# A change to a kernel

A Trainium2 kernel in raw Bass. Each change is traced through the code before it is run; then its result is given, and at the end why.

## The inputs

From the reference program:

~~~python
kernel_name = 'mk_gnn_ffn_d2_gnn_r32_b5c84f'
~~~

The reference program's inputs, by name, type and shape:

~~~text
x: float32 [10000, 512]
src: int32 [5000]
dst: int32 [5000]
edge_type_2: int32 [5000]
edge_weight1: float32 [5000, 1]
L0_gnn_basis1: float32 [30, 512, 512]
L0_gnn_att1: float32 [2, 30]
L0_gnn_gate_w1: float32 [2, 512, 1]
L0_gnn_root1: float32 [512, 512]
L0_gnn_bias1: float32 [512]
L0_gnn_basis2: float32 [30, 512, 512]
L0_gnn_att2: float32 [2, 30]
L0_gnn_gate_w2: float32 [2, 512, 1]
L0_gnn_root2: float32 [512, 512]
L0_gnn_bias2: float32 [512]
L0_ffn_gate_w: float32 [512, 16]
L0_ffn_w1: float32 [16, 512, 64]
L0_ffn_b1: float32 [16, 64]
L0_ffn_w2: float32 [16, 64, 512]
L0_ffn_b2: float32 [16, 512]
L0_ffn_sw1: float32 [512, 64]
L0_ffn_sb1: float32 [64]
L0_ffn_sw2: float32 [64, 512]
L0_ffn_sb2: float32 [512]
L1_gnn_eps: float32 [4]
L1_gnn_We: float32 [4, 1, 512]
L1_gnn_be: float32 [4, 512]
L1_gnn_W1: float32 [4, 512, 512]
L1_gnn_b1: float32 [4, 512]
L1_gnn_gamma: float32 [4, 512]
L1_gnn_beta: float32 [4, 512]
L1_gnn_W2: float32 [4, 512, 512]
L1_gnn_b2: float32 [4, 512]
L1_ffn_w_up: float32 [64, 512]
L1_ffn_w_down: float32 [512, 64]
~~~

## The kernel

This version passes the check below. Parts that the changes do not touch are left out, as marked.

~~~python
import concourse.bass as bass
from concourse import mybir
from concourse.alu_op_type import AluOpType as ALU
from contextlib import ExitStack, contextmanager
F32, F32R, BF16 = mybir.dt.float32, mybir.dt.float32r, mybir.dt.bfloat16
I32, U32 = mybir.dt.int32, mybir.dt.uint32
ACT = mybir.ActivationFunctionType
AX = mybir.AxisListType
P = 128
N, D, E = 10000, 512, 5000
KC = D // P
RELATIONS, BASES = 2, 30
EXPERTS, HID = 16, 64
CAP = 625
LAYERS = 4
GROUP = 256
TILES = GROUP // P
NG = -(-N // GROUP)
REST = N - (NG - 1) * GROUP
ET = -(-E // P)
EP = ET * P
# ... lines 22 to 27 stand in the diff
QT = 4
QGROUPS = LTILES // QT
NO_ROW = float(1 << 20)
def wait(eng, sem, value):
    if not isinstance(value, int) or value > 0:
        eng.wait_ge(sem, value)
def pipeline(eng, stages, count=NG, short_last=True, ways=2):
    deepest = max(lag for lag, _ in stages)
    first = deepest + ways
# ... lines 37 to 51 left out
def static_pipeline(stages, count):
    for r in range(count + max(lag for lag, _ in stages)):
        for lag, step in stages:
            if 0 <= r - lag < count:
                step(r - lag)
# ... lines 57 to 59 left out
        eng.nop(nofuse=True)
# ... lines 61 to 64 left out
def rows(dram, g, last):
    if last:
        return dram[g * GROUP:g * GROUP + REST, :].rearrange("(t p) d -> p t d", t=1)
    return dram[bass.ds(g * GROUP, GROUP), :].rearrange("(t p) d -> p t d", p=P)
def part(tile, last):
    return tile[0:REST, 0:1, :] if last else tile[:, :, :]
class Core:
    BANK, INDEXED = 56, 10
    def __init__(self, nc):
        self.nc = nc
        self.sems = [nc.alloc_semaphore(name=f"phase_sem{i}") for i in range(self.BANK)]
# ... lines 76 to 78 left out
    def span(names, sems):
        first = sems[names[0]].num
# ... lines 81 to 92 left out
            def sbuf(n, shape, dt=F32):
                return memory.enter_context(self.nc.sbuf_tensor(f"{name}_{n}", shape, dt))
# ... lines 95 to 108 left out
def row_stats(eng, s, g, x, bn, mv, last, negated=None):
# ... lines 110 to 121 left out
    eng.tensor_scalar(mv[0:n, 0:k, 1], mv[0:n, 0:k, 1], EPS, None, ALU.add).then_inc(s["var"], 1)
# ... lines 123 to 126 left out
    eng.tensor_tensor(rs[0:n, 0:k], mv[0:n, 0:k, 1], half[0:n, 0:k], ALU.pow).then_inc(s["rstd"], 1)
# ... lines 128 to 136 left out
EDGE_ROWS, LAST = 64 + ET, 64
# ... lines 138 to 153 left out
        self.table = [nc.dram_tensor(f"edge_table{k}", (EP, 4), F32).ap() for k in range(KEYS)]
# ... lines 155 to 163 left out
PARTS = ("hi", "lo")
# ... lines 165 to 174 left out
    W = 4
# ... lines 176 to 185 left out
        hl = sbuf("hl", [P, KEYS, 2, ET])
# ... lines 187 to 201 left out
        shift = sbuf("shift", [ET, EDGE_ROWS])
# ... lines 203 to 212 left out
        bn = [sbuf(f"bn{q}", [P, TILES, 6]) for q in range(W)]
        mv = [sbuf(f"mv{q}", [P, TILES, 2]) for q in range(W)]
        rs, ng, nb = ([sbuf(f"{n}{q}", [P, TILES]) for q in range(W)] for n in ("rs", "ng", "nb"))
        ld, st = [s[f"ld{q}"] for q in range(W)], [s[f"st{q}"] for q in range(2)]
# ... lines 217 to 240 left out
        last = lambda g: g == NG - 1
# ... lines 242 to 263 left out
                    eng.tensor_tensor(nb[q][0:n, 0:k], ng[q][0:n, 0:k], rs[q][0:n, 0:k], ALU.mult).then_inc(s["nb"], 1)
# ... lines 265 to 282 left out
                def load(g):
                    q = g % W
                    if g == W - 1:
                        eng.wait_ge(s["zdone"], 16)
                    wait(eng, s["norm"], g - W + 1)
                    eng.dma_start(part(x[q], last(g)), rows(rows_in, g, last(g))).then_inc(ld[q], 16)
# ... lines 289 to 559 left out
        def sbuf(n, shape, dt=F32):
            return nc.alloc_sbuf_tensor(f"cst_{n}", shape, dt)
        self.half = sbuf("half", [P, KC])
        self.ident = sbuf("ident", [P, P])
# ... lines 564 to 567 left out
        self.before = early_sbuf("before", [P, P])
        self.after = early_sbuf("after", [P, P])
# ... lines 570 to 582 left out
class Split:
    def __init__(self, s, raw, value, hi, lo):
        self.s, self.raw, self.value, self.hi, self.lo = s, raw, value, hi, lo
    def load(self, eng):
        eng.dma_start(self.raw[:, :, :], self.value).then_inc(self.s["w"], 16)
    def high(self, eng):
        eng.wait_ge(self.s["w"], 16)
        eng.activation(self.hi[:, :, :], self.raw[:, :, :], ACT.Copy).then_inc(self.s["whi"], 1)
    def low(self, eng):
        eng.wait_ge(self.s["whi"], 1)
        eng.tensor_tensor(self.lo[:, :, :], self.raw[:, :, :], self.hi[:, :, :].bitcast(F32), ALU.subtract).then_inc(self.s["wlo"], 1)
# ... lines 594 to 596 left out
    eng.matmul(out, a_hi, b_hi, start=start, stop=False)
    eng.matmul(out, a_lo, b_hi, start=False, stop=False)
    return eng.matmul(out, a_hi, b_lo, start=False, stop=stop)
def relation_phase(core, cst, ed, table, gate_w, weights, bias, root):
    nc = core.nc
    W = 4
# ... lines 603 to 622 left out
        split = Split(s, sbuf("root_raw", [P, KC, D]), *root)
# ... lines 624 to 630 left out
        ga, st = [s[f"swg{q}"] for q in range(W)], [s[f"st{q}"] for q in range(W)]
# ... lines 632 to 683 left out
                    eng.tensor_tensor(xl[q][:, :], x[q][:, :], xh[q][:, :].bitcast(F32), ALU.subtract).then_inc(s["lo"], 1)
# ... lines 685 to 702 left out
                def low(t, h, q, last):
                    eng.wait_ge(s["pth"], t + 1)
                    eng.tensor_tensor(ptl[q % 2][:, :, :, :], A[q % 2][:, :, :, :], pth[q % 2][:, :, :, :].bitcast(F32),
                                      ALU.subtract).then_inc(s["ptl"], 1)
# ... lines 707 to 726 left out
                def high(t, h, q, last):
                    eng.wait_ge(s["A"], t + 1)
                    wait(eng, s["B"], t - 1)
                    eng.activation(pth[q % 2][:, :, :, :], A[q % 2][:, :, :, :], ACT.Copy).then_inc(s["pth"], 1)
# ... lines 731 to 754 left out
def root_phase(core, cst, ed, rows_in, root, half, rows_out, skip=None, normed=None, attr=None, fetch=None):
    nc = core.nc
    fin = skip is not None
    R, S = 4, 3
# ... lines 759 to 762 left out
        xin = [sbuf(f"xin{q}", [P, TILES, D]) for q in range(R)]
        agg = [sbuf(f"agg{q}", [P, TILES, D]) for q in range(R)]
# ... lines 765 to 768 left out
        nrm = [sbuf(f"nrm{q}", [P, TILES, D]) for q in range(S)] if fin else None
        bn, mv = [sbuf(f"bn{q}", [P, TILES, 6]) for q in range(S)], [sbuf(f"mv{q}", [P, TILES, 2]) for q in range(S)]
        rs, ng, nb = ([sbuf(f"{n}{q}", [P, TILES]) for q in range(S)] for n in ("rs", "ng", "nb"))
        T = [psum(f"T{q}", [P, KC, GROUP]) for q in range(2)]
        O = [psum(f"O{q}", [P, TILES, D]) for q in range(2)]
        ld, lx = [s[f"ld{q}"] for q in range(R)], [s[f"lx{q}"] for q in range(R)]
# ... lines 775 to 781 left out
        st, sn = [s[f"st{q}"] for q in range(S)], [s[f"sn{q}"] for q in range(S)]
        last = lambda g: g == NG - 1
# ... lines 784 to 787 left out
                def load(g):
                    q = g % R
                    wait(eng, s["T"], g - R + 1)
                    eng.dma_start(part(xin[q], last(g)), rows(rows_in, g, last(g))).then_inc(ld[q], 16)
                    if fetch and g == NG // 2:
                        load_weights(eng, *fetch, s["wld"])
                    if fin:
                        wait(eng, s["y"], g - R + 1)
                        eng.dma_start(part(skp[q], last(g)), rows(skip, g, last(g))).then_inc(lx[q], 16)
# ... lines 797 to 845 left out
                    eng.tensor_tensor(nb[q][0:n, 0:k], ng[q][0:n, 0:k], rs[q][0:n, 0:k], ALU.mult).then_inc(s["nb"], 1)
# ... lines 847 to 849 left out
                def high(g):
                    split_hi(eng, s, g, g % 2, last(g), T, xh)
# ... lines 852 to 874 left out
                def low(g):
                    split_lo(eng, s, g, g % 2, last(g), T, xh, xl)
# ... lines 877 to 897 left out
                        eng.tensor_copy(a_hi[j][:, :], a_in[j][:, :]).then_inc(s["at"], 1)
# ... lines 899 to 918 left out
    eng.tensor_tensor(xl[q][:, :, 0:w], T[q][:, :, 0:w], xh[q][:, :, 0:w].bitcast(F32), ALU.subtract).then_inc(s["lo"], 1)
# ... lines 920 to 923 left out
SL = CAP // TPE
ST = EXPERTS * TPE
BLOCK = 125
NB = N // BLOCK
# ... lines 928 to 932 left out
    M = HID + EXPERTS
    W = 4
# ... lines 935 to 942 left out
        xin, rsd, y = (ring(n, [P, TILES, D], ways=W) for n in ("xin", "rsd", "y"))
# ... lines 944 to 953 left out
        T = [psum(f"T{t}", [P, KC, P]) for t in range(TILES)]
# ... lines 955 to 958 left out
        ld, lr, st = ([s[f"{n}{q}"] for q in range(W)] for n in ("ld", "lr", "st"))
        last = lambda g: g == NG - 1
# ... lines 961 to 979 left out
                def load(g):
                    wait(eng, s["T"], turned(g - W) if g >= W else 0)
                    eng.dma_start(part(xin[g % W], last(g)), rows(rows_in, g, last(g))).then_inc(ld[g % W], 16)
# ... lines 983 to 1041 left out
                def high(g):
                    q = g % 2
                    wait(eng, s["hm"], g - 1)
                    for t, n in tiles(g):
                        eng.wait_ge(s["T"], turned(g - 1) + t + 1 if g else t + 1)
                        eng.activation(xh[q][:, :, t * P:t * P + n], T[t][:, :, 0:n], ACT.Copy).then_inc(s["hi"], 1)
                    if g == 0:
                        eng.wait_ge(s["w"], 80)
                        eng.activation(w1h[:, :, :], w1r[:, :, :], ACT.Copy)
                        eng.activation(w2h[:, :], w2r[:, :], ACT.Copy).then_inc(s["whi"], 1)
# ... lines 1052 to 1082 left out
                def low(g):
                    q = g % 2
                    for t, n in tiles(g):
                        ts = slice(t * P, t * P + n)
                        eng.wait_ge(s["hi"], turned(g - 1) + t + 1 if g else t + 1)
                        eng.tensor_tensor(xl[q][:, :, ts], T[t][:, :, 0:n], xh[q][:, :, ts].bitcast(F32), ALU.subtract).then_inc(s["lo"], 1)
                    if g == 0:
                        eng.wait_ge(s["whi"], 1)
                        eng.tensor_tensor(w1l[:, :, :], w1r[:, :, :], w1h[:, :, :].bitcast(F32), ALU.subtract)
                        eng.tensor_tensor(w2l[:, :], w2r[:, :], w2h[:, :].bitcast(F32), ALU.subtract).then_inc(s["wlo"], 1)
# ... lines 1093 to 1147 left out
        before = sbuf("before", [P, 1])
        last = sbuf("last", [P, LINE // BLOCK])
# ... lines 1150 to 1211 left out
                eng.tensor_tensor_scan(scan[:, :], eq[:, :], eq[:, :], 0.0, ALU.add, ALU.bypass).then_inc(s["sc"], 1)
# ... lines 1213 to 1233 left out
def routed_phase(core, cst, rows_in, w1, b1, w2, b2, table, ends, routed):
    nc = core.nc
    R = 3
    K = HID + 1
    WIDE = 2 * BLOCK + 1
    HALF = SL * TPE // 2 + 2 - SL * TPE // 2 % 2
    names = ("w0 w1 whi wlo tab0 tab ends io base first hot look line cnt tok T hi lo hm act gh gl one O ev swg0 swg1 swg2 sws")
    with core.phase("routed", names) as (s, sbuf, psum):
# ... lines 1242 to 1260 left out
        T = [psum(f"T{j}", [P, KC, P]) for j in range(2)]
# ... lines 1262 to 1268 left out
        with nc.Block() as block:
# ... lines 1270 to 1307 left out
            def _(eng):
# ... lines 1309 to 1316 left out
                def turn_and_down(r):
                    e, f = r - 2, r - 3
                    for i in span:
# ... lines 1320 to 1326 left out
                        if 0 <= f < EXPERTS:
# ... lines 1328 to 1330 left out
                            cols = slice(i * SL, (i + 1) * SL)
                            three(eng, O[n % 2][:, :], gh_f[:, cols], gl_f[:, cols], w2h[q][:, :], w2l[q][:, :], True, True).then_inc(s["O"], 1)
                def up(e):
# ... lines 1334 to 1337 left out
                    for b in range(2):
                        cols = slice(b * HALF, (b + 1) * HALF)
# ... lines 1340 to 1353 left out
            def _(eng):
# ... lines 1355 to 1366 left out
                def high(e):
                    wait(eng, s["hm"], e - 1)
                    for i in span:
                        n = e * TPE + i
                        eng.wait_ge(s["T"], n + 1)
                        eng.activation(xh[e % 2][:, :, i * SL:(i + 1) * SL], T[n % 2][:, :, 0:SL], ACT.Copy).then_inc(s["hi"], 1)
# ... lines 1373 to 1386 left out
            def _(eng):
# ... lines 1388 to 1407 left out
                    eng.tensor_tensor(w1l[q][:, :, :], w1r[q][:, :, :], w1h[q][:, :, :].bitcast(F32), ALU.subtract).then_inc(s["wlo"], 1)
                    eng.wait_ge(s["whi"], e * 2 + 2)
                    eng.tensor_tensor(w2l[q][:, :], w2r[q][:, :], w2h[q][:, :].bitcast(F32), ALU.subtract).then_inc(s["wlo"], 1)
                def low_and_weigh(r):
                    e, f = r - 2, r - 3
                    for i in span:
                        if 0 <= e < EXPERTS:
                            n = e * TPE + i
                            cols = slice(i * SL, (i + 1) * SL)
# ... lines 1417 to 1423 left out
                            eng.tensor_scalar(res[i][f % 2][:, :], O[n % 2][:, :], score[:, n:n + 1], None, ALU.mult).then_inc(s["ev"], 1)
# ... lines 1425 to 1444 left out
def layer_of(a, layer):
    v = a[bass.ds(layer, 1)]
    names = " ".join("abc"[:len(a.shape) - 1])
    return v.rearrange(f"one {names} -> (one {names.split()[0]}) {' '.join(names.split()[1:])}")
def message_phase(core, ed, table, layer, weight, ident, half, normal):
    nc = core.nc
# ... lines 1451 to 1463 stand in the diff
        x = [sbuf(f"x{q}", [P, D]) for q in range(R)]
        z = [sbuf(f"z{q}", [P, D]) for q in range(2)]
# ... lines 1466 to 1469 left out
        bn, mv = sbuf("bn", [P, ET, 6]), sbuf("mv", [P, ET, 2])
        rs, nb = sbuf("rs", [P, ET]), sbuf("nb", [P, ET])
# ... lines 1472 to 1474 left out
        ga, st = [s[f"swg{q}"] for q in range(R)], [s[f"st{q}"] for q in range(W)]
# ... lines 1476 to 1481 left out
        with nc.Block() as block:
            @block.sync
            def _(eng):
                eng.dma_start(attr_terms.ap().bitcast(F32), layer_of(ed.attr_rows, layer)).then_inc(s["terms"], 16)
# ... lines 1486 to 1490 left out
                split.load(eng)
                eng.wait_ge(s["zero"], 1)
                def store(t):
                    eng.wait_ge(s["res"], t + 1)
# ... lines 1495 to 1502 stand in the diff
                def gather(t):
                    if t >= R:
                        wait_sum(eng, t - R)
                    eng.indirect_dma_start(x[t % R][:, :], None, table,
                                           bass.IndirectOffsetOnAxis(ap=ed.partner[1][:, t:t + 1], axis=0)).then_inc(ga[t % R], 16)
                def rstd(t):
                    eng.wait_ge(s["var"], t + 1)
                    eng.tensor_tensor(rs[:, t:t + 1], mv[:, t, 1:2], half[:, 0:1], ALU.pow).then_inc(s["rstd"], 1)
                static_pipeline([(0, gather)] + ([(3, rstd)] if normal else []), ET)
            @block.vector
            def _(eng):
                def stats(t):
                    eng.wait_ge(ga[t % R], (t // R + 1) * 16)
                    eng.bn_stats(bn[:, t, :], x[t % R][:, :]).then_inc(s["bn"], 1)
                    eng.wait_ge(s["bn"], t + 1)
                    eng.bn_aggr(mv[:, t, :], bn[:, t, :]).then_inc(s["aggr"], 1)
                    eng.wait_ge(s["aggr"], t + 1)
                    eng.tensor_scalar(mv[:, t, 1:2], mv[:, t, 1:2], EPS, None, ALU.add).then_inc(s["var"], 1)
                def shift(t):
                    eng.wait_ge(s["rstd"], t + 1)
                    eng.scalar_tensor_tensor(nb[:, t:t + 1], mv[:, t, 0:1], -1.0, rs[:, t:t + 1], ALU.mult, ALU.mult).then_inc(s["nb"], 1)
# ... lines 1524 to 1531 left out
                def low(t):
                    eng.wait_ge(s["mh"], t + 1)
                    wait(eng, s["B"], t - W + 1)
# ... lines 1535 to 1545 stand in the diff
            def _(eng):
                def norm(t):
                    eng.wait_ge(s["nb"], t + 1)
                    eng.activation(x[t % R][:, :], x[t % R][:, :], ACT.Identity, bias=nb[:, t:t + 1], scale=rs[:, t:t + 1]).then_inc(s["nx"], 1)
                def high(t):
                    wait_sum(eng, t)
                    wait(eng, s["B"], t - W + 1)
                    eng.activation(mh[t % W][:, :], sum_of(t)[:, :], ACT.Relu).then_inc(s["mh"], 1)
                def result(t):
# ... lines 1555 to 1565 stand in the diff
                    if t == XR:
                        eng.wait_ge(s["more"], 16)
# ... lines 1568 to 1576 left out
                    if normal:
                        eng.wait_ge(s["nx"], t + 1)
                    else:
                        eng.wait_ge(ga[t % R], (t // R + 1) * 16)
                    eng.matmul(X[t % XR][:, :], ident[:, :], x[t % R][:, :], start=False, stop=True).then_inc(s["X"], 1)
# ... lines 1582 to 1590 left out
                static_pipeline([(0, attr), (2, sums)], ET)
                for q in range(W):
                    eng.wait_ge(st[q], 32 * (ET // W))
# ... lines 1594 to 1607 stand in the diff
        xh = [sbuf(f"xh{q}", [P, KC, GROUP], F32R) for q in range(2)]
        xl = [sbuf(f"xl{q}", [P, KC, GROUP], F32R) for q in range(2)]
        T = [psum(f"T{q}", [P, KC, GROUP]) for q in range(2)]
        O = [psum(f"O{q}", [P, KC, GROUP]) for q in range(2)]
        ld, ga = (s["ld0"], s["ld1"]), [s[f"swg{i}"] for i in range(R)]
        last = lambda g: g == NG - 1
        at = lambda g: slice(g * GROUP, g * GROUP + width_of(last(g)))
        mixed = lambda g: min((g + 1) * TILES, len(tiles))
        with nc.Block() as block:
            @block.sync
            def _(eng):
# ... lines 1619 to 1628 stand in the diff
                    g, t, n = tiles[j]
                    c = g * TILES + t
                    wait(eng, s["mix"], j - R + 1)
                    eng.indirect_dma_start(agg[j % R][0:n, :], None, ed.sums[1],
                                           bass.IndirectOffsetOnAxis(ap=ed.where[1][0:n, c:c + 1], axis=0)).then_inc(ga[j % R], 16)
                def rstd(g):
                    wait(eng, s["nx"], g - W + 1)
# ... lines 1636 to 1646 left out
            def _(eng):
# ... lines 1648 to 1654 left out
                def product(g):
                    w_, q = width_of(last(g)), g % 2
# ... lines 1657 to 1666 left out
            def _(eng):
# ... lines 1668 to 1672 left out
                def norm(g):
                    eng.wait_ge(s["nb"], g + 1)
                    for t, n in tiles_of(last(g)):
                        m = eng.activation(xin[g % 2][0:n, t, :], xin[g % 2][0:n, t, :], ACT.Identity,
                                           bias=nb[g % W][0:n, t:t + 1], scale=rs[g % W][0:n, t:t + 1])
                    m.then_inc(s["nx"], 1)
                def high(g):
                    split_hi(eng, s, g, g % 2, last(g), T, xh)
                eng.wait_ge(s["b1"], 16)
                if normal:
                    static_pipeline([(1, high), (0, norm), (2, evacuate)], NG)
                else:
                    static_pipeline([(0, high), (1, evacuate)], NG)
            @block.vector
            def _(eng):
                eng.wait_ge(s["eps"], 16)
# ... lines 1689 to 1695 stand in the diff
                    n, k = (REST, 1) if last(g) else (P, TILES)
                    wait(eng, s["nx"], g - W + 1)
                    eng.wait_ge(s["rstd"], g + 1)
                    eng.scalar_tensor_tensor(nb[g % W][0:n, 0:k], mv[g % W][0:n, 0:k, 0], -1.0, rs[g % W][0:n, 0:k],
                                             ALU.mult, ALU.mult).then_inc(s["nb"], 1)
                def mix(g):
# ... lines 1702 to 1708 stand in the diff
                        eng.scalar_tensor_tensor(xin[g % 2][0:n, t, :], xin[g % 2][0:n, t, :], e_t[0:n, :], agg[j % R][0:n, :],
# ... lines 1710 to 1718 stand in the diff
                if normal:
                    static_pipeline([(4, statistics(0, KC - 1)), (1, shift), (2, low), (4, statistics(KC - 1, KC)), (1, mix), (0, row_statistics)], NG)
                else:
# ... lines 1722 to 1730 stand in the diff
        mv = sbuf("mv", [P, KC, 2])
        rs = sbuf("rs", [P, KC])
        scl = sbuf("scl", [P, KC])
        ms = sbuf("ms", [P, KC])
# ... lines 1735 to 1750 stand in the diff
                eng.dma_start(b2t[:, :], b2[bass.ds(layer, 1), :].rearrange("one d -> (one d)").partition_broadcast(P)).then_inc(s["b2"], 16)
                def store(g, h, q, last):
                    wait_apart(eng, s["y"], g + 1)
                    eng.dma_start(rows(table, g, last), part(y[q], last)).then_inc(st[q], 16)
                pipeline(eng, [(0, store)])
                for q in range(2):
                    eng.wait_ge(st[q], 16 * (NG // 2))
            @block.gpsimd
            def _(eng):
                eng.wait_ge(s["var"], 1)
                eng.tensor_tensor(rs[:, :], mv[:, :, 1], cst.half[:, :], ALU.pow).then_inc(s["rstd"], 1)
            @block.vector
            def _(eng):
                for o in range(KC):
                    m = eng.bn_aggr(mv[:, o, :], stats[:, o, :, :].rearrange("a g k -> a (g k)"))
# ... lines 1766 to 1771 stand in the diff
                eng.wait_ge(s["sc"], 1)
                eng.tensor_tensor(ms[:, :], mv[:, :, 0], scl[:, :], ALU.mult).then_inc(s["mean"], 1)
                eng.wait_ge(s["mean"], 1)
                eng.tensor_tensor(shf[:, :], bt[:, :], ms[:, :], ALU.subtract).then_inc(s["aff"], 1)
# ... lines 1776 to 1782 stand in the diff
                    eng.wait_ge(s["M"], g + 1)
# ... lines 1784 to 1833 stand in the diff
        group = lambda dram, g: dram[g * LGROUP:(g + 1) * LGROUP, :].rearrange("(t p) d -> p t d", p=LT)
        def skip_at(g, t):
            if g == 0:
                return y[0:LT, 1, t, :].rearrange("p (a c) -> p a c", a=2)
            return hT[0:LT, 2 * t:2 * t + 2, (g - 1) * GROUP:g * GROUP]
# ... lines 1839 to 1854 stand in the diff
            @block.gpsimd
            def _(eng):
                eng.wait_ge(s["var"], 1)
                eng.tensor_tensor(rs[:, :], mv[:, :, 1], cst.half[:, :], ALU.pow).then_inc(s["rstd"], 1)
            @block.vector
            def _(eng):
                for o in range(KC):
                    m = eng.bn_aggr(mv[:, o, :], stats[:, o, :, :].rearrange("a g k -> a (g k)"))
# ... lines 1863 to 1868 stand in the diff
                eng.wait_ge(s["sc"], 1)
                eng.tensor_tensor(ms[:, :], mv[:, :, 0], scl[:, :], ALU.mult).then_inc(s["mean"], 1)
                eng.wait_ge(s["mean"], 1)
# ... lines 1872 to 1878 stand in the diff
                    eng.wait_ge(s["M"], g + 1)
                    wait(eng, s["y"], (g - 1) * TILES)
                    if g == 1:
                        eng.wait_ge(s["bn"], TILES)
                        eng.wait_ge(s["st"], BOTH * TILES)
                    for t in range(TILES):
                        eng.tensor_tensor(y[0:LT, q, t, :], O[g % 4][0:LT, t, :], b2t[0:LT, :], ALU.add).then_inc(s["add"], 1)
                def add_skip(g):
# ... lines 1887 to 1891 left out
                        eng.scalar_tensor_tensor(skip_at(g, t), own, 0.0, skip_at(g, t), ALU.max, ALU.add).then_inc(s["y"], 1)
# ... lines 1893 to 1914 stand in the diff
            @block.tensor
# ... lines 1916 to 1929 stand in the diff
    LVL = 127.0
    R, S = 6, 3
    names = ("ld0 ld1 ld2 ld3 ld4 ld5 st0 st1 st2 sm sq va vr rstd nb magic nrm amax unit lvl k0 rnd rnd3 T qT U h0 h1 h2 am2 u2 lv2 "
             "k1 s1 s2 T2 q2T O y wld wabs wsum wmean wclip wrec wrnd wq wT wcp")
    with core.phase("quant", names) as (s, sbuf, psum):
# ... lines 1935 to 1942 left out
        sm, df, dev, sq, va, vr, rs, nb, half = (sbuf(n, [LT, LTILES]) for n in ("sm", "df", "dev", "sq", "va", "vr", "rs", "nb", "half"))
# ... lines 1944 to 1949 left out
        T = [psum(f"T{q}", [P, QT, P]) for q in range(2)]
# ... lines 1951 to 1956 left out
        ld, st = [s[f"ld{q}"] for q in range(R)], [s[f"st{q}"] for q in range(S)]
# ... lines 1958 to 1962 left out
        with nc.Block() as block:
            @block.sync
            def _(eng):
                def load(g):
                    wait(eng, s["y"], (g - R + 1) * QT)
                    two_parts(eng, x[g % R][:, :, :], group(rows_in, g), ld[g % R])
# ... lines 1969 to 1984 left out
                    eng.tensor_tensor(rs[:, part_], vr[:, part_], half[:, part_], ALU.pow).then_inc(s["rstd"], 1)
            @block.vector
            def _(eng):
# ... lines 1988 to 2071 left out
                def shift(g):
# ... lines 2073 to 2076 left out
                        eng.scalar_tensor_tensor(nb[:, parts[g]], sm[:, parts[g]], -0.5, rs[:, parts[g]], ALU.mult, ALU.mult).then_inc(s["nb"], 1)
# ... lines 2078 to 2085 left out
            def _(eng):
                def norm(g):
# ... lines 2088 to 2157 left out
def scratch(nc, name, shape):
    return nc.dram_tensor(name, shape, F32).ap()
def first_gnn(core, cst, ed, a, x, normed, hidden, rows_out, normed_out, combined, weights):
    nc = core.nc
    for n, table in ((1, normed), (2, hidden)):
        with nc.sbuf_tensor(f"root_hi{n}", [P, KC, D], F32R) as hi, nc.sbuf_tensor(f"root_lo{n}", [P, KC, D], F32R) as lo:
# ... lines 2164 to 2169 left out
def first_ffn(core, cst, a, x, normed, probs, rows_out):
    nc = core.nc
    table, ends = scratch(nc, "slot_table", (EXPERTS * NB, 2 * BLOCK)), scratch(nc, "slot_ends", (EXPERTS * NB,))
# ... lines 2173 to 2176 left out
def second_gnn(core, cst, ed, a, g, skip, rows_out, stats, rowst):
    nc = core.nc
    def one_layer(layer, first, final):
        table = skip if first else g
# ... lines 2181 to 2195 stand in the diff
    one_layer(LAYERS - 1, False, True)
def second_ffn(core, cst, a, x, rowst, out):
    quantized_phase(core, cst, x, rowst, a["L1_ffn_w_up"], a["L1_ffn_w_down"], out)
def build(nc, a, out):
    core = Core(nc)
    ed = Edges(nc)
# ... lines 2202 to 2204 left out
    with ExitStack() as early:
        cst = Constants(core, early)
# ... lines 2207 to 2209 left out
        with nc.sbuf_tensor("room", [P, len(PARTS) * RELATIONS * KC, D], F32) as room:
            pass
        with nc.sbuf_tensor("relation_weights", [P, len(PARTS) * RELATIONS * KC, D], F32R) as weights:
            front_phase(core, ed, cst, a["src"], a["dst"], a["edge_type_2"], a["edge_weight1"], a["x"], normed0, networks, combined,
                        room, weights)
# ... lines 2215 to 2221 stand in the diff
_INS = """x src dst edge_type_2 edge_weight1 L0_gnn_basis1 L0_gnn_att1 L0_gnn_gate_w1 L0_gnn_root1 L0_gnn_bias1
    L0_gnn_basis2 L0_gnn_att2 L0_gnn_gate_w2 L0_gnn_root2 L0_gnn_bias2 L0_ffn_gate_w L0_ffn_w1 L0_ffn_b1 L0_ffn_w2
    L0_ffn_b2 L0_ffn_sw1 L0_ffn_sb1 L0_ffn_sw2 L0_ffn_sb2 L1_gnn_eps L1_gnn_We L1_gnn_be L1_gnn_W1 L1_gnn_b1
    L1_gnn_gamma L1_gnn_beta L1_gnn_W2 L1_gnn_b2 L1_ffn_w_up L1_ffn_w_down""".split()
# ... lines 2226 to 2246 left out
~~~

## The check

Each version is built for the chip and then run in the instruction-level simulator with its race detector on. The run must end, and the outputs must be finite and agree with the reference within bounds. A version can fail by a data race, a semaphore race, a deadlock, NaN or inf, wrong values, a read of memory that it has not written, or a refusal by the build. The simulator fills memory that was never written with NaN and refuses most reads of bytes that still belong to an earlier tile.

## Change 1, to the kernel above

~~~diff
--- before.py
+++ after.py
@@ -22,6 +22,7 @@
 EPS = 1e-5
 MAGIC = 1.5 * 2.0 ** 23
 LT, LT_MOST, BOTH = 125, 120, 32
+PAIRS = -(-NG // 2)
 LGROUP = TILES * LT
 LGROUPS = N // LGROUP
 LTILES = N // LT
@@ -1451,13 +1452,15 @@
     W, R, XR = 4, 8, 4
     CHUNK = 5
     HEAD = XR * P
+    SPLIT_AT = ET // 2
     summed = lambda t: normal or t % 2 == 0
     of_pe = lambda t: sum(summed(k) for k in range(t + 1))
     of_dve = lambda t: max(0, t + 1) - of_pe(t)
     names = ("w whi wlo terms more sel0 sel1 sel2 sel3 sel4 sel5 sel6 sel7 E X z mh ml B res zero H hres done st0 st1 st2 st3 "
-             "bn aggr var rstd nb nx swg0 swg1 swg2 swg3 swg4 swg5 swg6 swg7")
+             "bn aggr var rstd nb nx xin swg0 swg1 swg2 swg3 swg4 swg5 swg6 swg7")
     with core.phase("message", names) as (s, sbuf, psum):
-        split = Split(s, sbuf("weight_raw", [P, KC, D]), *weight)
+        split = Split(s, *weight)
+        raw = weight[0]
         edge_terms, attr_terms = sbuf("edge_terms", [TERMS, EP], F32R), sbuf("attr_terms", [TERMS, D], F32R)
         select = sbuf("select", [P, ET, P], F32R)
         borders = sbuf("borders", [EDGE_ROWS, D])
@@ -1495,8 +1498,12 @@
                     eng.dma_start(ed.sums[1][t * P:(t + 1) * P, :], res[t % W][:, :]).then_inc(st[t % W], 16)
                     eng.dma_start(borders[t:LAST + t + 1:LAST, :], res[t % W][0:P:P - 1, :]).then_inc(st[t % W], 16)
                 static_pipeline([(0, store)], ET)
+                eng.wait_ge(s["wlo"], 1)
+                for g in range(2):
+                    eng.dma_start(raw[:, g * TILES:(g + 1) * TILES, :], rows(table, g, False)).then_inc(s["xin"], 16)
                 eng.wait_ge(s["hres"], 1)
                 eng.dma_start(ed.sums[1][EP:EP + ET, :], hres[:, :]).then_inc(s["done"], 16)
+                eng.wait_ge(s["xin"], 32)
                 eng.wait_ge(s["done"], 16)
             @block.gpsimd
             def _(eng):
@@ -1535,11 +1542,13 @@
                     eng.scalar_tensor_tensor(ml[t % W][:, :], sum_of(t)[:, :], 0.0, mh[t % W][:, :].bitcast(F32),
                                              ALU.max, ALU.subtract).then_inc(s["ml"], 1)
                 eng.memset(borders[:, :], 0.0).then_inc(s["zero"], 1)
+                def weight_low(t):
+                    if t == SPLIT_AT:
+                        split.low(eng)
                 if normal:
-                    static_pipeline([(0, stats), (1, shift), (3, low)], ET)
+                    static_pipeline([(0, stats), (1, shift), (3, low), (3, weight_low)], ET)
                 else:
-                    static_pipeline([(0, add), (1, low)], ET)
-                split.low(eng)
+                    static_pipeline([(0, add), (1, low), (1, weight_low)], ET)
                 eng.wait_ge(s["H"], 1)
                 eng.tensor_copy(hres[:, :], H[:, :]).then_inc(s["hres"], 1)
             @block.scalar
@@ -1555,11 +1564,13 @@
                     eng.wait_ge(s["B"], t + 1)
                     wait(eng, st[t % W], t // W * 32)
                     eng.activation(res[t % W][:, :], B[t % 2][:, :], ACT.Copy).then_inc(s["res"], 1)
+                def weight_high(t):
+                    if t == SPLIT_AT:
+                        split.high(eng)
                 if normal:
-                    static_pipeline([(0, norm), (1, high), (3, result)], ET)
+                    static_pipeline([(0, norm), (1, high), (3, result), (3, weight_high)], ET)
                 else:
-                    static_pipeline([(0, high), (2, result)], ET)
-                split.high(eng)
+                    static_pipeline([(0, high), (2, result), (2, weight_high)], ET)
             @block.tensor
             def _(eng):
                 def attr(t):
@@ -1594,14 +1605,14 @@
                 eng.matmul(H[:, :], ed.merge[1][:, :], borders[:, :], start=True, stop=True).then_inc(s["H"], 1)
 def hidden_phase(core, cst, ed, table, eps, b1, w, layer, hT, stats, normal):
     nc = core.nc
-    wh, wl = w
+    raw, next_weight, wh, wl = w
     R, W = 3, 2
     tiles = [(g, t, n) for g in range(NG) for t, n in tiles_of(g == NG - 1)]
-    names = "eps eps1 b1 ld0 ld1 mix T hi lo M ev bn stats aggr var rstd nb nx swg0 swg1 swg2"
+    names = "eps eps1 b1 ld0 ld1 mix T hi lo M ev bn stats aggr var rstd nb nx w2 swg0 swg1 swg2"
     with core.phase("hidden", names) as (s, sbuf, psum):
         e_t = sbuf("eps", [P, 1])
         b1t = sbuf("b1", [P, KC])
-        xin = [sbuf(f"xin{q}", [P, TILES, D]) for q in range(2)]
+        xin = [raw[:, q * TILES:(q + 1) * TILES, :] for q in range(2)]
         rbn, mv = ([sbuf(f"{n}{q}", [P, TILES, k]) for q in range(W)] for n, k in (("rbn", 6), ("mv", 2)))
         rs, nb = ([sbuf(f"{n}{q}", [P, TILES]) for q in range(W)] for n in ("rs", "nb"))
         agg = [sbuf(f"agg{i}", [P, D]) for i in range(R)]
@@ -1619,10 +1630,12 @@
                 eng.dma_start(e_t[:, :], eps[bass.ds(layer, 1)].partition_broadcast(P)).then_inc(s["eps"], 16)
                 eng.dma_start(b1t[:, :], b1[bass.ds(layer, 1), :].rearrange("one (c p) -> (one p) c", p=P),
                               allow_slow_non_contiguous=True).then_inc(s["b1"], 16)
-                def load(g):
-                    wait(eng, s["T"], g - 1)
+                for g in range(2, NG):
+                    eng.wait_ge(s["T"], g - 1)
                     eng.dma_start(part(xin[g % 2], last(g)), rows(table, g, last(g))).then_inc(ld[g % 2], 16)
-                static_pipeline([(0, load)], NG)
+                eng.wait_ge(s["T"], NG)
+                eng.dma_start(raw[:, :, :], next_weight).then_inc(s["w2"], 16)
+                eng.wait_ge(s["w2"], 16)
             @block.gpsimd
             def _(eng):
                 def gather(j):
@@ -1689,7 +1702,7 @@
                 eng.tensor_scalar(e_t[:, :], e_t[:, :], 1.0, None, ALU.add).then_inc(s["eps1"], 1)
                 eng.wait_ge(s["eps1"], 1)
                 def row_statistics(g):
-                    eng.wait_ge(ld[g % 2], (g // 2 + 1) * 16)
+                    wait(eng, ld[g % 2], g // 2 * 16)
                     wait(eng, s["nb"], g - W + 1)
                     row_stats(eng, s, g, xin[g % 2], rbn[g % W], mv[g % W], last(g))
                 def shift(g):
@@ -1702,7 +1715,7 @@
                     if normal:
                         eng.wait_ge(s["nx"], g + 1)
                     else:
-                        eng.wait_ge(ld[g % 2], (g // 2 + 1) * 16)
+                        wait(eng, ld[g % 2], g // 2 * 16)
                     for t, n in tiles_of(last(g)):
                         j = g * TILES + t
                         eng.wait_ge(ga[j % R], (j // R + 1) * 16)
@@ -1710,9 +1723,11 @@
                                                  ALU.mult, ALU.add).then_inc(s["mix"], 1)
                 def statistics(first, end):
                     def step(g):
+                        if g % 2 == 0 and not last(g):
+                            return
                         eng.wait_ge(s["ev"], g + 1)
                         for o in range(first, end):
-                            eng.bn_stats(stats[:, o, g, :], hT[:, o, at(g)]).then_inc(s["bn"], 1)
+                            eng.bn_stats(stats[:, o, g // 2, :], hT[:, o, g // 2 * 2 * GROUP:at(g).stop]).then_inc(s["bn"], 1)
                     return step
                 def low(g):
                     split_lo(eng, s, g, g % 2, last(g), T, xh, xl)
@@ -1722,9 +1737,9 @@
                     static_pipeline([(0, mix), (1, low), (2, statistics(0, KC))], NG)
 def output_phase(core, cst, table, gamma, beta, b2, weight, layer, hT, stats):
     nc = core.nc
-    names = "w whi wlo ld b2 agg var rstd sc mean aff nrm hi lo M add y st0 st1"
+    names = "whi wlo n0 h0 l0 ld b2 agg var rstd sc mean aff nrm hi lo M add y st0 st1"
     with core.phase("output", names) as (s, sbuf, psum):
-        _, wh, wl = weight
+        raw, wh, wl = weight
         gm = sbuf("gm", [P, KC])
         bt = sbuf("bt", [P, KC])
         b2t = sbuf("b2t", [P, D])
@@ -1735,16 +1750,13 @@
         shf = sbuf("shf", [P, KC])
         hh = [sbuf(f"hh{q}", [P, KC, GROUP], F32R) for q in range(2)]
         hl = [sbuf(f"hl{q}", [P, KC, GROUP], F32R) for q in range(2)]
-        y_both = sbuf("y", [P, 2, TILES, D])
-        y = [y_both[:, q] for q in range(2)]
-        split = Split(s, y_both.ap().rearrange("a q t d -> a (q t) d"), *weight)
+        y = [raw[:, q * TILES:(q + 1) * TILES, :] for q in range(2)]
         O = [psum(f"O{q}", [P, TILES, D]) for q in range(2)]
         st = (s["st0"], s["st1"])
         at = lambda g, w_: slice(g * GROUP, g * GROUP + w_) if isinstance(g, int) else bass.ds(g * GROUP, w_)
         with nc.Block() as block:
             @block.sync
             def _(eng):
-                split.load(eng)
                 for t, a in ((gm, gamma), (bt, beta)):
                     eng.dma_start(t[:, :], a[bass.ds(layer, 1), :].rearrange("one (c p) -> (one p) c", p=P),
                                   allow_slow_non_contiguous=True).then_inc(s["ld"], 16)
@@ -1766,6 +1778,11 @@
                 m.then_inc(s["agg"], 1)
                 eng.wait_ge(s["agg"], 1)
                 eng.tensor_scalar(mv[:, :, 1], mv[:, :, 1], EPS, None, ALU.add).then_inc(s["var"], 1)
+                def weight_low(c):
+                    eng.wait_ge(s["whi"], c + 1)
+                    eng.tensor_tensor(wl[:, c, :], raw[:, c, :], wh[:, c, :].bitcast(F32), ALU.subtract).then_inc(s["wlo"], 1)
+                for c in range(KC // 2):
+                    weight_low(c)
                 eng.wait_ge(s["rstd"], 1)
                 eng.wait_ge(s["ld"], 32)
                 eng.tensor_tensor(scl[:, :], rs[:, :], gm[:, :], ALU.mult).then_inc(s["sc"], 1)
@@ -1776,7 +1793,12 @@
                 eng.wait_ge(s["b2"], 16)
                 def low(g, h, q, last):
                     w_ = width_of(last)
-                    eng.wait_ge(s["hi"], g + 1)
+                    if isinstance(g, int) and g == 0:
+                        for o in range(KC):
+                            eng.wait_ge(s["h0"], o + 1)
+                            eng.tensor_tensor(hl[q][:, o, 0:w_], hT[:, o, 0:w_], hh[q][:, o, 0:w_].bitcast(F32), ALU.subtract).then_inc(s["l0"], 1)
+                        return
+                    eng.wait_ge(s["hi"], g)
                     eng.tensor_tensor(hl[q][:, :, 0:w_], hT[:, :, at(g, w_)], hh[q][:, :, 0:w_].bitcast(F32), ALU.subtract).then_inc(s["lo"], 1)
                 def add(g, h, q, last):
                     n, k = (REST, 1) if last else (P, TILES)
@@ -1784,50 +1806,63 @@
                     wait(eng, st[q], h * 16)
                     eng.tensor_tensor(part(y[q], last), part(O[q], last), b2t[0:n, :].unsqueeze(1).to_broadcast([n, k, D]),
                                       ALU.add).then_inc(s["add"], 1)
-                split.low(eng)
+                for c in range(KC // 2, KC):
+                    weight_low(c)
                 pipeline(eng, [(0, low), (1, add)])
             @block.scalar
             def _(eng):
                 def normal(g, h, q, last):
                     w_ = width_of(last)
+                    if isinstance(g, int) and g == 0:
+                        for o in range(KC + 1):
+                            if o < KC:
+                                eng.activation(hT[:, o, 0:w_], hT[:, o, 0:w_], ACT.Relu, bias=shf[:, o:o + 1], scale=scl[:, o:o + 1]).then_inc(s["n0"], 1)
+                            if o > 0:
+                                eng.wait_ge(s["n0"], o)
+                                eng.activation(hh[q][:, o - 1, 0:w_], hT[:, o - 1, 0:w_], ACT.Copy).then_inc(s["h0"], 1)
+                        return
                     for o in range(KC):
                         m = eng.activation(hT[:, o, at(g, w_)], hT[:, o, at(g, w_)], ACT.Relu, bias=shf[:, o:o + 1], scale=scl[:, o:o + 1])
                     m.then_inc(s["nrm"], 1)
-                    eng.wait_ge(s["nrm"], g + 1)
+                    eng.wait_ge(s["nrm"], g)
                     wait_apart(eng, s["M"], g - 1)
                     eng.activation(hh[q][:, :, 0:w_], hT[:, :, at(g, w_)], ACT.Copy).then_inc(s["hi"], 1)
                 def finish(g, h, q, last):
                     eng.wait_ge(s["add"], g + 1)
                     eng.activation(part(y[q], last), part(y[q], last), ACT.Relu).then_inc(s["y"], 1)
-                split.high(eng)
+                for c in range(KC):
+                    eng.activation(wh[:, c, :], raw[:, c, :], ACT.Copy).then_inc(s["whi"], 1)
                 eng.wait_ge(s["aff"], 1)
                 pipeline(eng, [(0, normal), (2, finish)])
             @block.tensor
             def _(eng):
                 def product(g, h, q, last):
-                    eng.wait_ge(s["lo"], g + 1)
+                    starts = isinstance(g, int) and g == 0
+                    if not starts:
+                        eng.wait_ge(s["lo"], g)
                     wait(eng, s["add"], g - 1)
                     for t, n in tiles_of(last):
                         ts = slice(t * P, t * P + n)
                         for c in range(KC):
+                            if starts and t == 0:
+                                eng.wait_ge(s["l0"], c + 1)
+                                eng.wait_ge(s["wlo"], c + 1)
                             m = three(eng, O[q][0:n, t, :], hh[q][:, c, ts], hl[q][:, c, ts], wh[:, c, :], wl[:, c, :], c == 0, c == KC - 1)
                     m.then_inc(s["M"], 1)
-                eng.wait_ge(s["wlo"], 1)
                 pipeline(eng, [(0, product)])
 def two_parts(eng, out, in_, sem):
     eng.dma_start(out[0:LT_MOST], in_[0:LT_MOST]).then_inc(sem, 16)
     eng.dma_start(out[LT_MOST:LT], in_[LT_MOST:LT]).then_inc(sem, 16)
 def last_output_phase(core, cst, table, skip, gamma, beta, b2, weight, layer, hT, stats, rowst):
     nc = core.nc
-    names = "w whi wlo ld b2 agg var rstd sc mean aff nrm hi lo M add y bn st sk0 sk1 sk2 sk3"
+    names = "whi wlo n0 h0 l0 ld b2 agg var rstd sc mean aff nrm hi lo M add y bn st sk0 sk1 sk2 sk3"
     with core.phase("output", names) as (s, sbuf, psum):
-        _, wh, wl = weight
+        raw, wh, wl = weight
         gm, bt, rs, scl, ms, shf = (sbuf(n, [P, KC]) for n in ("gm", "bt", "rs", "scl", "ms", "shf"))
         b2t = sbuf("b2t", [P, D])
         mv = sbuf("mv", [P, KC, 2])
         hh, hl = ([sbuf(f"{n}{q}", [P, KC, LGROUP], F32R) for q in range(2)] for n in ("hh", "hl"))
-        y = sbuf("y", [P, 2, TILES, D])
-        split = Split(s, y.ap().rearrange("a q t d -> a (q t) d"), *weight)
+        y = raw.ap().rearrange("a (q t) d -> a q t d", q=2)
         O = [psum(f"O{q}", [P, TILES, D]) for q in range(4)]
         sk = [s[f"sk{q}"] for q in range(4)]
         cols = lambda g: slice(g * LGROUP, (g + 1) * LGROUP)
@@ -1839,16 +1874,15 @@
         with nc.Block() as block:
             @block.sync
             def _(eng):
-                split.load(eng)
                 for t, a in ((gm, gamma), (bt, beta)):
                     eng.dma_start(t[:, :], a[bass.ds(layer, 1), :].rearrange("one (c p) -> (one p) c", p=P),
                                   allow_slow_non_contiguous=True).then_inc(s["ld"], 16)
                 eng.dma_start(b2t[:, :], b2[bass.ds(layer, 1), :].rearrange("one d -> (one d)").partition_broadcast(P)).then_inc(s["b2"], 16)
                 def load_skip(g):
                     if g == 0:
-                        eng.wait_ge(s["wlo"], 1)
+                        eng.wait_ge(s["wlo"], KC)
                     else:
-                        eng.wait_ge(s["lo"], g + 1)
+                        eng.wait_ge(s["lo"], g)
                     for t in range(TILES):
                         two_parts(eng, skip_at(g, t), group(skip, g)[:, t, :].rearrange("p (a c) -> p a c", a=2), sk[g % 4])
                 static_pipeline([(0, load_skip)], LGROUPS)
@@ -1863,6 +1897,11 @@
                 m.then_inc(s["agg"], 1)
                 eng.wait_ge(s["agg"], 1)
                 eng.tensor_scalar(mv[:, :, 1], mv[:, :, 1], EPS, None, ALU.add).then_inc(s["var"], 1)
+                def weight_low(c):
+                    eng.wait_ge(s["whi"], c + 1)
+                    eng.tensor_tensor(wl[:, c, :], raw[:, c, :], wh[:, c, :].bitcast(F32), ALU.subtract).then_inc(s["wlo"], 1)
+                for c in range(KC // 2):
+                    weight_low(c)
                 eng.wait_ge(s["rstd"], 1)
                 eng.wait_ge(s["ld"], 32)
                 eng.tensor_tensor(scl[:, :], rs[:, :], gm[:, :], ALU.mult).then_inc(s["sc"], 1)
@@ -1872,7 +1911,12 @@
                 eng.tensor_tensor(shf[:, :], bt[:, :], ms[:, :], ALU.subtract).then_inc(s["aff"], 1)
                 eng.wait_ge(s["b2"], 16)
                 def low(g):
-                    eng.wait_ge(s["hi"], g + 1)
+                    if g == 0:
+                        for o in range(KC):
+                            eng.wait_ge(s["h0"], o + 1)
+                            eng.tensor_tensor(hl[0][:, o, :], hT[:, o, cols(g)], hh[0][:, o, :].bitcast(F32), ALU.subtract).then_inc(s["l0"], 1)
+                        return
+                    eng.wait_ge(s["hi"], g)
                     eng.tensor_tensor(hl[g % 2][:, :, :], hT[:, :, cols(g)], hh[g % 2][:, :, :].bitcast(F32), ALU.subtract).then_inc(s["lo"], 1)
                 def add(g):
                     q = g % 2
@@ -1893,22 +1937,32 @@
                     for t in range(TILES):
                         eng.wait_ge(s["y"], g * TILES + t + 1)
                         eng.bn_stats(rowst[0:LT, g * TILES + t, :], skip_at(g, t)).then_inc(s["bn"], 1)
-                split.low(eng)
+                for c in range(KC // 2, KC):
+                    weight_low(c)
                 static_pipeline([(2, add), (0, low), (2, add_skip)], LGROUPS)
             @block.scalar
             def _(eng):
                 def normal(g):
+                    if g == 0:
+                        for o in range(KC + 1):
+                            if o < KC:
+                                eng.activation(hT[:, o, cols(g)], hT[:, o, cols(g)], ACT.Relu, bias=shf[:, o:o + 1], scale=scl[:, o:o + 1]).then_inc(s["n0"], 1)
+                            if o > 0:
+                                eng.wait_ge(s["n0"], o)
+                                eng.activation(hh[0][:, o - 1, :], hT[:, o - 1, cols(g)], ACT.Copy).then_inc(s["h0"], 1)
+                        return
                     for o in range(KC):
                         m = eng.activation(hT[:, o, cols(g)], hT[:, o, cols(g)], ACT.Relu, bias=shf[:, o:o + 1], scale=scl[:, o:o + 1])
                     m.then_inc(s["nrm"], 1)
-                    eng.wait_ge(s["nrm"], g + 1)
+                    eng.wait_ge(s["nrm"], g)
                     wait(eng, s["M"], g - 1)
                     eng.activation(hh[g % 2][:, :, :], hT[:, :, cols(g)], ACT.Copy).then_inc(s["hi"], 1)
                 def store(g):
                     for t in range(TILES):
                         eng.wait_ge(s["y"], g * TILES + t + 1)
                         two_parts(eng, group(table, g)[:, t, :].rearrange("p (a c) -> p a c", a=2), skip_at(g, t), s["st"])
-                split.high(eng)
+                for c in range(KC):
+                    eng.activation(wh[:, c, :], raw[:, c, :], ACT.Copy).then_inc(s["whi"], 1)
                 eng.wait_ge(s["aff"], 1)
                 static_pipeline([(0, normal), (3, store)], LGROUPS)
                 eng.wait_ge(s["st"], BOTH * TILES * LGROUPS)
@@ -1916,14 +1970,16 @@
             def _(eng):
                 def product(g):
                     q = g % 2
-                    eng.wait_ge(s["lo"], g + 1)
+                    wait(eng, s["lo"], g)
                     wait(eng, s["add"], (g - 3) * TILES)
                     for t in range(TILES):
                         ts = slice(t * LT, (t + 1) * LT)
                         for c in range(KC):
+                            if g == 0 and t == 0:
+                                eng.wait_ge(s["l0"], c + 1)
+                                eng.wait_ge(s["wlo"], c + 1)
                             m = three(eng, O[g % 4][0:LT, t, :], hh[q][:, c, ts], hl[q][:, c, ts], wh[:, c, :], wl[:, c, :], c == 0, c == KC - 1)
                     m.then_inc(s["M"], 1)
-                eng.wait_ge(s["wlo"], 1)
                 static_pipeline([(0, product)], LGROUPS)
 def quantized_phase(core, cst, rows_in, rowst, w_up, w_down, out):
     nc = core.nc
@@ -2181,15 +2237,16 @@
         name = "first" if first else "final" if final else "inner"
         def weight(name):
             return a[name][bass.ds(layer, 1)].rearrange("one (c p) n -> (one p) c n", p=P)
-        with nc.sbuf_tensor(f"layer_hi_{name}", [P, KC, D], F32R) as hi, nc.sbuf_tensor(f"layer_lo_{name}", [P, KC, D], F32R) as lo:
-            message_phase(core, ed, table, layer, (weight("L1_gnn_W1"), hi, lo), cst.ident, cst.half, first)
+        with nc.sbuf_tensor(f"layer_hi_{name}", [P, KC, D], F32R) as hi, nc.sbuf_tensor(f"layer_lo_{name}", [P, KC, D], F32R) as lo, \
+                nc.sbuf_tensor(f"layer_raw_{name}", [P, KC, D], F32) as raw:
+            message_phase(core, ed, table, layer, (raw, weight("L1_gnn_W1"), hi, lo), cst.ident, cst.half, first)
             with nc.sbuf_tensor(f"hT_{name}", [P, KC, N], F32) as hT:
-                hidden_phase(core, cst, ed, table, a["L1_gnn_eps"], a["L1_gnn_b1"], (hi, lo), layer, hT, stats, first)
+                hidden_phase(core, cst, ed, table, a["L1_gnn_eps"], a["L1_gnn_b1"], (raw, weight("L1_gnn_W2"), hi, lo), layer, hT, stats, first)
                 affine = a["L1_gnn_gamma"], a["L1_gnn_beta"], a["L1_gnn_b2"]
                 if final:
-                    last_output_phase(core, cst, rows_out, skip, *affine, (weight("L1_gnn_W2"), hi, lo), layer, hT, stats, rowst)
+                    last_output_phase(core, cst, rows_out, skip, *affine, (raw, hi, lo), layer, hT, stats, rowst)
                 else:
-                    output_phase(core, cst, g, *affine, (weight("L1_gnn_W2"), hi, lo), layer, hT, stats)
+                    output_phase(core, cst, g, *affine, (raw, hi, lo), layer, hT, stats)
     one_layer(0, True, False)
     with nc.Fori(1, LAYERS - 1) as layer:
         one_layer(layer, False, False)
@@ -2215,7 +2272,7 @@
             first_gnn(core, cst, ed, a, a["x"], normed0, hidden, x1, normed1, combined, weights)
         first_ffn(core, cst, a, x1, normed1, probs, x2)
     x3 = scratch(nc, "x3", (N, D))
-    with nc.sbuf_tensor("h_stats", [P, KC, NG, 6], F32) as stats:
+    with nc.sbuf_tensor("h_stats", [P, KC, PAIRS, 6], F32) as stats:
         rowst = stats.ap().rearrange("a c g k -> a (c g) k")[:, 0:LTILES, :]
         second_gnn(core, cst, ed, a, g, x2, x3, stats, rowst)
         second_ffn(core, cst, a, x3, rowst, out)
~~~

### Trace

1. The hunks in order.
   - Constants: `PAIRS = -(-NG // 2)` is added.
   - `message_phase`: `SPLIT_AT = ET // 2`, a new semaphore `xin`, and the weight's raw tile now comes from the caller (`raw = weight[0]`).
   - Message sync: after the stores it waits `wlo`, then loads row groups 0 and 1 into `raw`.
   - Message vector and scalar: `split.low` and `split.high` move from after their pipelines into stages `weight_low` and `weight_high`, which act at t == SPLIT_AT.
   - `hidden_phase`: `xin` becomes two slices of `raw`, loads start at g = 2, and the next weight is loaded into `raw` at the end. `ld` thresholds drop by 16, and `bn_stats` covers pairs of groups.
   - `output_phase` and `last_output_phase`: no weight load, a per-chunk split (`whi`, `wlo` up to KC), group 0 handled per chunk with `n0 h0 l0`, and `y` aliases `raw`.
   - `second_gnn`: allocates `layer_raw_*` and passes the tuples. `build`: `h_stats` has PAIRS slots.

2. Numbers. E = 5000 gives ET = 40 and SPLIT_AT = 20. N = 10000 and GROUP = 256 give NG = 40, REST = 16 and PAIRS = 20. D = 512, KC = 4.

3. Message argument order. `Split(s, *weight)` receives (raw, value, hi, lo), which matches `__init__(self, s, raw, value, hi, lo)`. The raw tile is written by `split.load(eng)` on sync and is read by `high` after `w` reaches 16.

4. Do the early row loads overwrite raw while it is being split? Sync waits `wlo` at 1. `low` increments it after waiting `whi`, so both readers are finished by then. Sync later waits `xin` at 32, the full count of two DMAs, so neither load remains in flight. This place is ordered, provided `wlo` is ever incremented.

5. Is it ever incremented? The first layer runs `one_layer(0, True, False)`, so `normal` is true. `static_pipeline` runs each round r through its stages in list order, calling `step(r - lag)`.
   - Vector: `[(0, stats), (1, shift), (3, low), (3, weight_low)]`.
   - Scalar: `[(0, norm), (1, high), (3, result), (3, weight_high)]`.
   Both weight stages act on t = 20, hence in round 23 of their own engine.

6. First trips, to find the offset between the engines. Vector round 0 does stats(0), and round 1 does stats(1) and shift(0), bringing `nb` to 1. Scalar round 0 begins with norm(0), which waits `nb` at 1. In general norm(r), first in scalar round r, waits `nb` at r + 1, and that value comes from shift(r) in vector round r + 1. Scalar round r therefore cannot pass its first stage until vector has entered round r + 1.

7. Does the ordinary traffic still flow? Vector low(20) in round 23 waits `mh` at 21. That comes from high(20) in scalar round 21, behind norm(21), which needs shift(21) from vector round 22. Vector round 22 precedes round 23, so this direction is satisfiable. The slot-reuse waits, such as that on `B`, refer to earlier tiles.

8. The middle trip, round 23. Vector issues stats(23), shift(22) (`nb` reaches 23), low(20), and weight_low(20). The last calls `split.low`, whose first line is `eng.wait_ge(self.s["whi"], 1)`. The only increment of `whi` in this phase is in `split.high`, called from weight_high(20).
   Scalar in round 23 starts with norm(23), `eng.wait_ge(s["nb"], t + 1)`, which is `nb` at 24. That increment belongs to shift(23), in vector round 24. Vector is held in round 23 at `whi`. Scalar reaches weight_high(20) only after norm(23), high(22) and result(20).

9. Could anything break this cycle? `nb` has one producer, shift, with one increment per tile, and stands at 23 when vector blocks. Each engine has its own instruction stream, and the Trainium skill's overview page says engines synchronize only through semaphores. Vector's wait therefore keeps shift(23) behind it, and scalar's wait keeps `split.high` behind norm(23). The omitted vector lines 1524 to 1531 precede `low` and do not alter the printed stage lists. Before the change both split calls came after their pipelines, so neither stood between shift(23) and norm(23). The cycle is closed: vector waits for scalar's weight_high, and scalar waits for vector's shift(23).

10. The non-normal variant, briefly. Vector is `[(0, add), (1, low), (1, weight_low)]` and scalar `[(0, high), (2, result), (2, weight_high)]`. Vector blocks at round 21 on `whi`. Scalar reaches weight_high(20) at round 22, after high(22) and result(20). high(22) goes through `wait_sum`; tile 22 is even, so `summed(22)` makes it a PE sum, while the count of vector sums needed is that of the left-out helper. This is not needed for the verdict, since layer 0 runs first.

11. Hidden loads. row_statistics for g = 0 and 1 waits nothing, the data having been loaded in the message phase. For g = 2 it waits `ld[0]` at 16, the first increment on it; for g = 39 it waits `ld[1]` at 304, the 19th load (3, 5, …, 39). Load g waits `T` at g - 1, so tile g - 2 has been transposed. The weight load waits `T` at 40. These counts agree.

12. Paired statistics. Step g = 1 takes columns 0 to 512; step g = 39 takes 9728 to 10000, 272 columns in slot 19. Slots 0 to 19 are all written. `rowst` takes 4 × 20 = 80 rows, and LTILES = 10000 / 125 = 80, an exact fit.

13. Output group 0. `h0` and `l0` reach 4, and the product for t = 0 waits c + 1 on `l0` and `wlo`. Later groups use `g` in place of `g + 1`, because group 0 no longer increments `nrm`, `hi` or `lo`. Vector issues all `weight_low` steps before `add` writes `y` over `raw`; each waits `whi`, and `add` waits `M`, which comes after the first product's waits for `wlo` up to 4, so the reads of `raw` are over.

14. Space. `raw` (8 KiB per partition) replaces `weight_raw`, the two `xin` tiles and `y`, each of the same size, and `h_stats` halves. Nothing grows.

15. Weighing. The only fault found is the cycle in step 8. It depends on no timing: in layer 0's message phase vector stops at `whi` ≥ 1 and scalar at `nb` ≥ 24, and the rest of the kernel waits behind them. The forecast is a deadlock, before any of the altered hidden or output code runs.

Verdict before the run: it deadlocks (chance of passing: 3 in 100).

### Result

The version deadlocked.

~~~text
DeadlockException: Deadlock detected!
simulate(): machine quiescent with 16 timeline(s) still parked — deadlock:
  Core 0: DVE waits for SP, SP waits for ACT, ACT waits for DVE.
  The program has branches, so an instruction said to be still to come may never run.
  Core 0: DVE is stuck at I-19663 (TensorTensor, kernel.py:594): phase_sem1 (Sem101) is 0 and must be >= 1. SP I-37546 (DMACopy, kernel.py:1854) would add 16, but comes 651 instructions after I-19110, where SP is stuck; 25 more instructions would add to it.
  Core 0: SP is stuck at 
~~~

## Trying a fix

Step 8 found it: `phase_sem1`, second of the message names, is `whi`, at 0 under `split.low`'s wait for 1. ACT needs DVE's shift(23). The SP increment listed is likely a later phase's reuse. `weight_low` must follow shift(23); the other variant's order closes no cycle.

~~~diff
--- before.py
+++ after.py
@@ -1547,5 +1547,5 @@
                         split.low(eng)
                 if normal:
-                    static_pipeline([(0, stats), (1, shift), (3, low), (3, weight_low)], ET)
+                    static_pipeline([(0, stats), (1, shift), (3, low), (4, weight_low)], ET)
                 else:
                     static_pipeline([(0, add), (1, low), (1, weight_low)], ET)
~~~

With lag 4, weight_low(20) runs in vector round 24, after shift(23) and low(21). Scalar then passes norm(23); high(22) and result(20) need only norm(22) and low(20) behind them, so `split.high` is reached. Counts, tiles and space stay the same. The altered hidden and output code runs for the first time; its printed counts and the order of the `raw` reuse agree, and the left-out helpers are the remaining risk. Chance of passing: 86 in 100.

The patched version passed the check.

The run confirms that lag 4 ends the deadlock and that the altered phases run to correct outputs; the patched version was not run on a chip. The patch cures the fault, giving up one round's earlier `split.low`. "`weight_low` must follow shift(23)" holds while `weight_high` stays at lag 3; at lag 1 it would reach `split.high` behind norm(21), which waits for shift(21) (not run). The forecast's "only" leaves out two printed waits for earlier tiles: `B` at 19 in high(22) and `st[0]` at 160 in result(20). What raises `B`, and what `wait_sum` waits for, stands in left-out lines.

## Why change 1 failed

A stage may wait on another engine only if everything that the signal still needs from the waiting stream, directly or through other engines, comes earlier in that stream. The rule follows from the code's in-order streams and mutual waits. Before the change both split calls followed their pipelines, which protected them. The Trainium skill's page on hangs lists unsatisfiable waits, so a chip would hang too (not run).

The trace in hindsight. The forecast of a deadlock was right. Step 8 decided it, with the offset of step 6. The message confirms the vector end at `whi` and names ACT as waiting for DVE; it does not print the scalar value. Step 9 leaned on left-out vector lines, but claimed only that they leave the printed stage lists alone. Step 10 left the other layers open because `wait_sum` is left out; the pass settles that, since the patched version keeps that variant's stage lists and its layers ran to the end. It also keeps the lines that steps 4 and 11 to 14 found sound, and as a whole they passed in the simulator; no run tested any of them alone.

To carry over. When a step that waits on another engine moves into a software pipeline, compare the rounds on both engines: the waiting engine must already have issued everything that the producer needs from it, directly or through other engines, to reach the increment.
